# A change to a kernel

A Trainium2 kernel in raw Bass. Each change is traced through the code before it is run; then its result is given, and at the end why.

## The inputs

The reference program's inputs, by name, type and shape:

~~~text
x: float32 [4, 256, 512]
ctx_4096: float32 [4, 1601, 512]
mask_BxSxS2_ff0: float32 [4, 256, 1601]
L0_xattn_wq: float32 [512, 4096]
L0_xattn_wk: float32 [512, 1024]
L0_xattn_wv: float32 [512, 1024]
L0_xattn_wo: float32 [4096, 512]
L0_ffn_gate: float32 [8, 16]
L0_ffn_kernel: float32 [512, 512]
L0_ffn_bias: float32 [512]
L0_ffn_lora_A: float32 [16, 32, 512]
L0_ffn_lora_B: float32 [16, 512, 32]
L0_ffn_lora_A_shared: float32 [32, 512]
L0_ffn_lora_B_shared: float32 [512, 32]
~~~

## The kernel

This version passes the check below. Parts that the changes do not touch are left out, as marked.

~~~python
from contextlib import ExitStack
import concourse.bass as bass
import concourse.mybir as mybir
from concourse.alu_op_type import AluOpType as ALU
F32 = mybir.dt.float32
F32R = mybir.dt.float32r
ACT = mybir.ActivationFunctionType
AX = mybir.AxisListType
P = 128
BATCH, SQ, DM = 4, 256, 512
SK = 1601
HEADS, KVH, DH = 32, 8, 128
HPG = HEADS // KVH
DC = DM // P
QT = SQ // P
NT = BATCH * QT
HW = HPG * P
SKP = SK + 1
KTILES = -(-SK // P)
KREM = SK - (KTILES - 1) * P
KCH = [(0, 402, 402), (402, 400, 400), (802, 400, 400), (1202, 400, 399)]
NCH = len(KCH)
SCH = HPG * NCH
PARTS = [(0, 0), (0, 1), (1, 0)]
RING = 3
TV, TH = -(-KTILES // 4), KTILES + 1
TG = TV + 2 * TH
LORAS, RANK = 16, 32
EPS = 1e-5
# ... lines 30 to 34 left out
    PAIRS = KVH // 2
    with ExitStack() as ctx:
        sb = lambda name, shape, dt=F32: ctx.enter_context(nc.sbuf_tensor(name, shape, dt))
        ps = lambda name: ctx.enter_context(nc.psum_tensor(name, [P, 512], F32))
        ident = sb("q_ident", [P, P])
        xt = sb("q_x", [P, NT, DM])
        xn = sb("q_norm", [P, NT, DM])
        stats = sb("q_stats", [P, NT, 6])
        mean_var = sb("q_mean_var", [P, NT, 2])
        var_eps = sb("q_var_eps", [P, NT])
        minus_half = sb("q_minus_half", [P, NT])
        rstd = sb("q_rstd", [P, NT])
        cos_t = sb("q_cos", [P, 512])
        sin_t = sb("q_sin", [P, 512])
        xT_hl = sb("q_xT_hl", [P, 2, DC, NT * P], F32R)
        w_raw = sb("q_w_raw", [P, 2, DC, HW])
        w_hl = sb("q_w_hl", [P, 2, 2, DC, HW], F32R)
# ... lines 52 to 56 left out
        x_in, tab_in = sem("q_x_in"), sem("q_tab_in")
        w_in = [sem(f"q_w_in{i}") for i in range(2)]
        ident_set, ident_done, half_set = sem("q_ident_set"), sem("q_ident_done"), sem("q_half_set")
        stat_done, aggr_done, veps_done = sem("q_stat_done"), sem("q_aggr_done"), sem("q_veps_done")
        rstd_done, xn_done = sem("q_rstd_done"), sem("q_xn_done")
        t_filled, t_hi, t_lo = sem("q_t_filled"), sem("q_t_hi"), sem("q_t_lo")
        w_hi, w_lo = sem("q_w_hi"), sem("q_w_lo")
# ... lines 64 to 68 left out
        block = ctx.enter_context(nc.Block())
        @block.sync
        def _(sp):
            sp.dma_start(xt[:, :, :], x.rearrange("b (t p) d -> p (b t) d", p=P)).then_inc(x_in, 16)
            sp.dma_start(cos_t[:, :], cos_q).then_inc(tab_in, 16)
            sp.dma_start(sin_t[:, :], sin_q).then_inc(tab_in, 16)
            for s in range(2):
                sp.dma_start(w_raw[:, s, :, :], wq_v[:, :, s * HW:(s + 1) * HW]).then_inc(w_in[s], 16)
            def store(group, s):
                sp.wait_ge(q_lo, (group + 1) * CH + LO_CREDIT)
                sp.dma_start(q_scratch[bass.ds(group, 1), :, :, :].rearrange("o n p w -> p (o n) w").bitcast(F32),
                             q_out[:, s, :, :, :].rearrange("p n h w -> p n (h w)").bitcast(F32)).then_inc(q_stored[s], 16)
            with sp.Fori(0, PAIRS - 1) as pair:
                for s in range(2):
                    group = pair * 2 + s
                    sp.wait_ge(w_lo, group + 1)
                    sp.dma_start(w_raw[:, s, :, :], wq_v[:, :, bass.ds((group + 2) * HW, HW)]).then_inc(w_in[s], 16)
                    store(group, s)
            for s in range(2):
                store(KVH - 2 + s, s)
            for s in range(2):
                sp.wait_ge(q_stored[s], 16 * (PAIRS + 1))
# ... lines 91 to 123 left out
        def _(act):
            for s in range(2):
                act.sem_inc(q_stored[s], 16)
            def weights_hi(group, s, turn):
                act.wait_ge(w_in[s], 16 * (turn + 1))
                act.wait_ge(q_filled, (group - 1) * CH + FILLED_CREDIT)
                act.activation(w_hl[:, s, 0, :, :], w_raw[:, s, :, :], ACT.Copy).then_inc(w_hi, 1)
            def queries_hi(pair, s, last=False):
                group = pair * 2 + s
                act.wait_ge(q_stored[s], 16 * (pair + 1))
                for c in range(CH):
                    hh, tc = divmod(c, 2)
                    if c == CH // 2 and not last:
                        weights_hi(group + 1, 1 - s, pair + s)
                    act.wait_ge(q_sum, group * CH + c + 1)
                    act.activation(q_out[:, s, tc * 4:tc * 4 + 4, 0, hh * P:(hh + 1) * P],
                                   rot[:, c % 2, :].rearrange("p (n q) -> p n q", q=P), ACT.Copy).then_inc(q_hi, 1)
            weights_hi(0, 0, 0)
            for n in range(NT):
                act.wait_ge(t_filled, n + 1)
                act.activation(xT_hl[:, 0, :, n * P:(n + 1) * P],
                               t_bank[n % 2][:, :].rearrange("p (c q) -> p c q", q=P), ACT.Copy).then_inc(t_hi, 1)
            with act.Fori(0, PAIRS - 1) as pair:
                for s in range(2):
                    queries_hi(pair, s)
            queries_hi(PAIRS - 1, 0)
            queries_hi(PAIRS - 1, 1, last=True)
# ... lines 151 to 185 left out
        def _(pe):
            pe.sem_inc(q_filled, FILLED_CREDIT)
            pe.wait_ge(ident_done, 1)
            for n in range(NT):
                pe.wait_ge(xn_done, n + 1)
                if n >= 2:
                    pe.wait_ge(t_lo, n - 1)
                for c in range(DC):
                    last = pe.transpose(t_bank[n % 2][:, c * P:(c + 1) * P], xn[:, n, c * P:(c + 1) * P], ident[:, :])
                last.then_inc(t_filled, 1)
            pe.wait_ge(t_lo, NT)
            with pe.Fori(0, PAIRS) as pair:
                for s in range(2):
                    group = pair * 2 + s
                    pe.wait_ge(w_lo, group + 1)
                    for c in range(CH):
                        hh, tc = divmod(c, 2)
                        bank = q_bank[c % 4]
                        pe.wait_ge(q_mul, group * CH + c - 3 + MUL_CREDIT)
                        steps = [(a, b, k) for a, b in PARTS for k in range(DC)]
                        for a, b, k in steps:
                            last = pe.matmul(bank[:, :], w_hl[:, s, a, k, hh * P:(hh + 1) * P],
                                             xT_hl[:, b, k, tc * 512:(tc + 1) * 512],
                                             start=(a, b, k) == steps[0], stop=(a, b, k) == steps[-1])
                        last.then_inc(q_filled, 1)
def attention_stage(nc, sem, ctx_t, mask, wk, wv, cos_k, sin_k, q_scratch, o_scratch):
    with ExitStack() as ctx:
        sb = lambda name, shape, dt=F32: ctx.enter_context(nc.sbuf_tensor(name, shape, dt))
        ps = lambda name: ctx.enter_context(nc.psum_tensor(name, [P, 512], F32))
        ident = sb("a_ident", [P, P])
# ... lines 216 to 220 left out
        w_raw = sb("a_w_raw", [P, DC, DH])
# ... lines 222 to 244 left out
        ident_set, ident_done = sem("a_ident_set"), sem("a_ident_done")
# ... lines 246 to 250 left out
        w_in = sem("a_w_in")
        wk_hi, wk_lo, wv_hi, wv_lo = sem("a_wk_hi"), sem("a_wk_lo"), sem("a_wv_hi"), sem("a_wv_lo")
        p_filled, vT_done = sem("a_p_filled"), sem("a_vT_done")
        k_mul, k_sum, k_hi, k_lo = sem("a_k_mul"), sem("a_k_sum"), sem("a_k_hi"), sem("a_k_lo")
# ... lines 255 to 263 left out
        VOFF = [TV, 0]
# ... lines 265 to 269 left out
        EXP_PARTS = [(0, 802), (802, SK)]
# ... lines 271 to 291 left out
        block = ctx.enter_context(nc.Block())
        @block.sync
        def _(sp):
# ... lines 295 to 299 left out
            def load_w(w, g):
                sp.dma_start(w_raw[:, :, :], w.rearrange("(c p) n -> p c n", p=P)[:, :, bass.ds(g * DH, DH)]).then_inc(w_in, 16)
# ... lines 302 to 326 left out
            def head(b, g, hg, kind):
                T = t_base(hg)
# ... lines 329 to 361 left out
        def _(pool):
# ... lines 363 to 387 left out
            def head(b, g, hg, kind):
                T = t_base(hg)
# ... lines 390 to 401 left out
        def _(act):
# ... lines 403 to 411 left out
            def high(n, T, t, i):
                act.wait_ge(t_filled, T + i + 1)
                bank, j = t_bank[i % RING], i - VOFF[t]
                if j < -1:
                    act.activation(v_hl[:, 0, 4 * i:4 * i + 4, :], bank[:, :].rearrange("p (j d) -> p j d", d=DH),
                                   ACT.Copy).then_inc(t_hi, 1)
                elif j == -1:
                    act.activation(v_hl[0:KREM, 0, KTILES - 1, :], bank[0:KREM, 0:DH], ACT.Copy).then_inc(t_hi, 1)
                elif j < KTILES:
                    if j >= RING:
                        act.wait_ge(pv_done, n * KTILES + j - RING + 1)
                    rows = key_rows(j)
                    act.activation(pT_hl[0:rows, j % RING, 0, :], bank[0:rows, :], ACT.Copy).then_inc(t_hi, 1)
                else:
                    act.activation(inv_rows[:, :], bank[:, :], ACT.Copy).then_inc(t_hi, 1)
            def half(n, T, t, more, next_b, done=0):
# ... lines 428 to 460 left out
            def head(b, g, hg, kind):
                T = t_base(hg)
# ... lines 463 to 470 left out
        def _(dve):
            def read_scores(n, t, k):
                u, c = divmod(k, NCH)
                start, _, width = KCH[c]
# ... lines 475 to 482 left out
            def context(b, q):
                c, start, real = piece(q)
                dve.wait_ge(ctx_hi, b * PIECES + q + 1)
                dve.tensor_tensor(out=ctxT_hl[:, 1, c, start:start + real], in0=ctx_raw[:, q % 2, 0:real],
                                  in1=ctxT_hl[:, 0, c, start:start + real].bitcast(F32), op=ALU.subtract).then_inc(ctx_lo, 1)
            def low(T, t, i):
                dve.wait_ge(t_hi, T + i + 1)
                bank, j = t_bank[i % RING], i - VOFF[t]
                if j < -1:
                    high, dst = v_hl[:, 0, 4 * i:4 * i + 4, :], v_hl[:, 1, 4 * i:4 * i + 4, :]
                    src = bank[:, :].rearrange("p (j d) -> p j d", d=DH)
                elif j == -1:
                    high, dst = (v_hl[0:KREM, h, KTILES - 1, :] for h in range(2))
                    src = bank[0:KREM, 0:DH]
                else:
                    high, dst = (pT_hl[0:key_rows(j), j % RING, h, :] for h in range(2))
                    src = bank[0:key_rows(j), :]
                dve.tensor_tensor(out=dst, in0=src, in1=high.bitcast(F32), op=ALU.subtract).then_inc(t_lo, 1)
            def half(n, T, t, more, hg, b, next_b, done=0):
                for i in range(done, 2):
                    low(T, t, i)
                if more:
                    dve.wait_ge(mask_in[1 - t], 16 * ((next_b if t == 1 and next_b is not None else b) + 1))
                for i in range(STEPS[t]):
# ... lines 507 to 511 left out
                    if t == 0 and next_b is not None and i < PIECES:
                        context(next_b, i)
                    if i == SUM_AT:
                        dve.wait_ge(exp_done, (n + 1) * HPG * 2)
                        dve.tensor_tensor(out=row_sum[:, :], in0=part_sum[:, t, :, 0], in1=part_sum[:, t, :, 1],
                                          op=ALU.add).then_inc(sum_done, 1)
# ... lines 518 to 524 left out
            def keys(hg, T=None):
                for c, (start, width, _) in enumerate(KCH):
                    i = hg * NCH + c
                    if c == NCH - 1 and T is not None:
                        low(T, 1, 0)
                        low(T, 1, 1)
                    bank, r = p_bank[c % 2], c % 2
                    dve.wait_ge(p_filled, hg * 2 * NCH + c + 1)
                    if T is not None or c >= 2:
                        dve.wait_ge(k_lo, i - 1)
                    cols = slice(start, start + width)
                    dve.tensor_tensor(out=rot[0:64, r, 0:width], in0=bank[64:128, 0:width], in1=sin_t[64:128, cols], op=ALU.mult)
                    dve.tensor_tensor(out=rot[64:128, r, 0:width], in0=bank[0:64, 0:width], in1=sin_t[0:64, cols], op=ALU.mult)
                    dve.tensor_tensor(out=straight[:, r, 0:width], in0=bank[:, 0:width], in1=cos_t[:, cols], op=ALU.mult).then_inc(k_mul, 1)
                    dve.wait_ge(k_mul, i + 1)
                    dve.tensor_tensor(out=rot[:, r, 0:width], in0=rot[:, r, 0:width], in1=straight[:, r, 0:width],
                                      op=ALU.add).then_inc(k_sum, 1)
            def prologue():
                dve.sem_inc(s_read, READ_CREDIT)
                dve.sem_inc(t_lo, TURN_CREDIT)
# ... lines 545 to 551 left out
            def head(b, g, hg, kind):
                T = t_base(hg)
                next_b = b + 1 if kind == "next batch" else None
                half(hg * 2, T, 0, True, hg, b, next_b)
                if kind != "end":
                    keys(hg + 1, T + TV + TH)
                half(hg * 2 + 1, T + TV + TH, 1, kind != "end", hg, b, next_b, done=2 if kind != "end" else 0)
            over_heads(dve, prologue, head)
        @block.tensor
        def _(pe):
            def project(w_hl, bank, start, width):
                steps = [(a, b, k) for a, b in PARTS for k in range(DC)]
                for a, b, k in steps:
                    last = pe.matmul(bank[:, 0:width], w_hl[:, a, k, :], ctxT_hl[:, b, k, start:start + width],
                                     start=(a, b, k) == steps[0], stop=(a, b, k) == steps[-1])
                last.then_inc(p_filled, 1)
            def keys(hg, b, T=None):
                pe.wait_ge(wk_lo, hg + 1)
                pe.wait_ge(ctx_lo, (b + 1) * PIECES)
                for c, (start, width, _) in enumerate(KCH):
                    if c == NCH - 1 and T is not None:
# ... lines 573 to 577 left out
            def values(hg):
                pe.wait_ge(wv_lo, hg + 1)
                for c, (start, width, _) in enumerate(KCH):
# ... lines 581 to 585 left out
            def scores(n, t, k):
                u, c = divmod(k, NCH)
                start, width, _ = KCH[c]
                pe.wait_ge(s_read, n * SCH + k - 1 + READ_CREDIT)
                for i, (a, b) in enumerate(PARTS):
                    last = pe.matmul(s_bank[k % 2][:, 0:width], qT_hl[:, t, a, u * P:(u + 1) * P],
                                     kT_hl[:, b, start:start + width], start=i == 0, stop=i == 2)
                last.then_inc(s_filled, 1)
            def fill(n, T, t, i, hg):
                pe.wait_ge(t_lo, T + max(0, i - RING + 1))
                bank, j = t_bank[i % RING], i - VOFF[t]
                if j < 0:
                    tiles = range(4 * i, min(4 * i + 4, KTILES))
                    pe.wait_ge(vT_done, hg * NCH + sum(start < (tiles[-1] + 1) * P for start, _, _ in KCH))
                    for v in tiles:
                        rows = key_rows(v)
                        last = pe.transpose(bank[0:rows, (v % 4) * P:(v % 4 + 1) * P], vT[:, v * P:v * P + rows], ident[:, :])
                elif j < KTILES:
                    if j == 0:
                        pe.wait_ge(exp_done, (n + 1) * HPG * 2)
                    rows = key_rows(j)
                    for u in range(HPG):
                        last = pe.transpose(bank[0:rows, u * P:(u + 1) * P], probs[:, t, u, j * P:j * P + rows], ident[:, :])
                else:
                    pe.wait_ge(wide_done, n + 1)
                    for u in range(HPG):
                        last = pe.transpose(bank[:, u * P:(u + 1) * P], inv_wide[:, u, :], ident[:, :])
                last.then_inc(t_filled, 1)
            def half(n, T, t, more, hg, done=0):
                for i in range(done, 2):
                    fill(n, T, t, i, hg)
                for i in range(STEPS[t]):
                    if i + 2 <= STEPS[t]:
                        fill(n, T, t, i + 2, hg)
                    if more:
                        for k in chunks_at[t][i]:
                            if k == 0:
                                pe.wait_ge(q_in[1 - t], 16 * (hg + 1 + t))
                            if t == 1 and k < NCH:
                                pe.wait_ge(k_lo, (hg + 1) * NCH + k + 1)
                            scores(n + 1, 1 - t, k)
                    j = i - VOFF[t]
                    if j >= 0:
                        rows = key_rows(j)
                        pe.wait_ge(t_lo, T + i + 1)
                        for p, (a, b) in enumerate(PARTS):
                            last = pe.matmul(o_bank[:, :], v_hl[0:rows, a, j, :], pT_hl[0:rows, j % RING, b, :],
                                             start=j == 0 and p == 0, stop=j == KTILES - 1 and p == 2)
                        last.then_inc(pv_done, 1)
            def prologue():
                pe.sem_inc(t_filled, TURN_CREDIT)
                pe.wait_ge(ident_done, 1)
                pe.wait_ge(pad_set, 1)
                keys(0, 0)
                pe.wait_ge(q_in[0], 16)
                pe.wait_ge(k_lo, NCH)
                for k in range(SCH):
                    scores(0, 0, k)
            def head(b, g, hg, kind):
                T = t_base(hg)
                values(hg)
                half(hg * 2, T, 0, True, hg)
                if kind != "end":
# ... lines 649 to 656 stand in the diff
        w_hl = sb("p_w_hl", [P, 2, 2, HPG, DM], F32R)
# ... lines 658 to 795 stand in the diff
        def _(pool):
            pool.memset(ident[:, :], 0.0).then_inc(ident_set, 1)
            pool.memset(minus_half[:, :], -0.5).then_inc(half_set, 1)
# ... lines 799 to 846 stand in the diff
                dve.tensor_copy(diag[rows, :], ident[rows, rows]).then_inc(diag_done, 1)
            dve.wait_ge(diag_done, APK)
            dve.wait_ge(gates_in, 16 * APK)
# ... lines 850 to 931 stand in the diff
        sem = lambda name: ctx.enter_context(nc.semaphore(name))
        q_scratch = nc.dram_tensor("q_scratch", (KVH, NT, P, 2 * HW), F32R, kind="Internal").ap()
# ... lines 934 to 942 stand in the diff
    angle = np.arange(SKP, dtype=f)[None, :] * inv_freq[:, None]
    cos, sin = np.cos(angle.astype(np.float64)), np.sin(angle.astype(np.float64))
    cos, sin = np.concatenate([cos, cos]), np.concatenate([sin, -sin])
    scale = 1.0 / np.sqrt(float(DH))
    q = lambda a: np.tile(a[:, :SQ] * scale, (1, 512 // SQ)).astype(f)
    return q(cos), q(sin), cos.astype(f), sin.astype(f)
_INS = ["x", "ctx_4096", "mask_BxSxS2_ff0", "L0_xattn_wq", "L0_xattn_wk", "L0_xattn_wv", "L0_xattn_wo",
        "L0_ffn_gate", "L0_ffn_kernel", "L0_ffn_bias", "L0_ffn_lora_A", "L0_ffn_lora_B",
        "L0_ffn_lora_A_shared", "L0_ffn_lora_B_shared"]
_TABLES = ["cos_q", "sin_q", "cos_k", "sin_k"]
def kernel(**inputs):
    import numpy as np
    import concourse.bacc as bacc
    from concourse.bass_utils import run_bass_kernel_spmd
    nc = bacc.Bacc("TRN2", target_bir_lowering=False, num_devices=1)
# ... lines 958 to 960 left out
    for name, a in named:
        arrays[f"in_{name}"] = a
        args.append(nc.dram_tensor(f"in_{name}", a.shape, mybir.dt.from_np(a.dtype), kind="ExternalInput").ap())
    args.append(nc.dram_tensor("out", (BATCH, SQ, DM), F32, kind="ExternalOutput").ap())
    program(nc, *args)
    r = run_bass_kernel_spmd(nc, [arrays], core_ids=[0])
    return r.results[0]["out"]
~~~

## The check

Each version is built for the chip and then run in the instruction-level simulator with its race detector on. The run must end, and the outputs must be finite and agree with the reference within bounds. A version can fail by a data race, a semaphore race, a deadlock, NaN or inf, wrong values, a read of memory that it has not written, or a refusal by the build. The simulator fills memory that was never written with NaN and refuses most reads of bytes that still belong to an earlier tile.

## Change 1, to the kernel above

~~~diff
--- before.py
+++ after.py
@@ -649,8 +649,12 @@
                     keys(hg + 1, b + 1 if kind == "next batch" else b, T + TV + TH)
                 half(hg * 2 + 1, T + TV + TH, 1, kind != "end", hg, done=2 if kind != "end" else 0)
             over_heads(pe, prologue, head)
-def projection_stage(nc, sem, x, wo, o_scratch, x2):
-    PAIRS = KVH // 2
+def output_stage(nc, sem, x, wo, kern, bias, gate_t, lora_a, lora_b_t, a_shared_t, b_shared_t, o_scratch, out):
+    NK = LORAS * RANK // P
+    APK = P // RANK
+    ORDER = [4, 5, 6, 7, 0, 1, 2, 3]
+    HALF = NT // 2
+    LAST = KVH - 1
     with ExitStack() as ctx:
         sb = lambda name, shape, dt=F32: ctx.enter_context(nc.sbuf_tensor(name, shape, dt))
         w_raw = sb("p_w_raw", [P, 2, HPG, DM])
@@ -658,138 +662,88 @@
         o_raw = sb("p_o_raw", [P, 2, NT, HW])
         o_hl = sb("p_o_hl", [P, 2, 2, NT, HW], F32R)
         xt = sb("p_x", [P, NT, DM])
+        ident = sb("p_ident", [P, P])
+        diag = sb("p_diag", [P, RANK])
+        bias_rows = sb("p_bias", [P, DM])
+        gates = sb("p_gates", [P, NK, NT])
+        G = sb("p_G", [P, NK, NT, RANK])
+        asT_raw = sb("p_asT_raw", [P, DC, RANK])
+        bsT_raw = sb("p_bsT_raw", [RANK, DM])
+        asT_hl = sb("p_asT_hl", [P, 2, DC, RANK], F32R)
+        bsT_hl = sb("p_bsT_hl", [RANK, 2, DM], F32R)
+        aT_hl = sb("p_aT_hl", [P, 2, DC, NT * RANK], F32R)
+        bT_hl = sb("p_bT_hl", [P, 2, 2, DM], F32R)
+        stats = sb("p_stats", [P, NT, 6])
+        mean_var = sb("p_mean_var", [P, NT, 2])
+        var_eps = sb("p_var_eps", [P, NT])
+        minus_half = sb("p_minus_half", [P, 1])
+        rstd = sb("p_rstd", [P, NT])
+        a_raw = o_raw[:, 1, 0:HALF, :]
+        bT_raw = o_raw[:, 1, HALF:NT, :]
+        xn = o_raw[:, 0, :, :]
+        y = o_raw[:, 1, :, :]
+        xT_hl = o_hl[:, 0, :, :, :]
+        k_hl = w_hl[:, 0, :, :, :]
+        ax_hl = w_hl[:, 1, :, 0:2, :]
+        axs_hl = w_hl[0:RANK, 1, :, 2:4, :]
         acc = [ctx.enter_context(nc.psum_tensor(f"p_acc{n}", [P, DM], F32)) for n in range(NT)]
-        x_in = sem("p_x_in")
+        x_in, bias_in, gates_in, lora_in = sem("p_x_in"), sem("p_bias_in"), sem("p_gates_in"), sem("p_lora_in")
         w_in = [sem(f"p_w_in{s}") for s in range(2)]
         o_in = [sem(f"p_o_in{s}") for s in range(2)]
+        ident_set, ident_done, half_set, zeroed = sem("p_ident_set"), sem("p_ident_done"), sem("p_half_set"), sem("p_zeroed")
+        diag_done, G_done = sem("p_diag_done"), sem("p_G_done")
+        shared_hi, shared_lo = sem("p_shared_hi"), sem("p_shared_lo")
+        lora_filled, lora_hi, lora_lo = sem("p_lora_filled"), sem("p_lora_hi"), sem("p_lora_lo")
         w_hi, w_lo, o_hi, o_lo = sem("p_w_hi"), sem("p_w_lo"), sem("p_o_hi"), sem("p_o_lo")
-        group_done = sem("p_group_done")
-        x2_done = sem("p_x2_done")
-        GROUP_CREDIT = 2
-        wo_v = wo.rearrange("(g h p) n -> g p h n", p=P, h=HPG)
+        tile_done = sem("p_tile_done")
+        x2_done, stat_done, aggr_done, veps_done = sem("p_x2_done"), sem("p_stat_done"), sem("p_aggr_done"), sem("p_veps_done")
+        rstd_done, xn_done, xb_done = sem("p_rstd_done"), sem("p_xn_done"), sem("p_xb_done")
+        xT_filled, xT_hi, xT_lo = sem("p_xT_filled"), sem("p_xT_hi"), sem("p_xT_lo")
+        ax_filled, ax_hi, ax_lo = sem("p_ax_filled"), sem("p_ax_hi"), sem("p_ax_lo")
+        y_filled, y_done, stored = sem("p_y_filled"), sem("p_y_done"), sem("p_stored")
+        def lora_fills():
+            for i in range(2):
+                yield acc[i][:, :].rearrange("p (c m) -> p c m", c=2), [aT_hl[:, h, 2 * i:2 * i + 2, :] for h in range(2)]
+            for i in range(2):
+                yield acc[2 + i][:, :], [bT_hl[:, h, i, :] for h in range(2)]
+        def ax_fills(half):
+            for q in range(APK):
+                rows, cols = slice(q * RANK, (q + 1) * RANK), slice(q * P, (q + 1) * P)
+                yield acc[0][rows, cols], [ax_hl[rows, h, half, cols] for h in range(2)]
+            yield acc[1][0:RANK, :], [axs_hl[:, h, half, :] for h in range(2)]
+        AX_PARTS = APK + 1
+        Y_BANK = [2, 3, 4, 5, 6, 7, 0, 1]
         block = ctx.enter_context(nc.Block())
         @block.sync
         def _(sp):
-            def load(group, s):
-                sp.dma_start(w_raw[:, s, :, :], wo_v[bass.ds(group, 1), :, :, :].rearrange("o p h n -> (o p) h n")).then_inc(w_in[s], 16)
+            def load_w(src, s):
+                sp.dma_start(w_raw[:, s, :, :], src).then_inc(w_in[s], 16)
+            def load_group(group, s):
+                load_w(wo.rearrange("(g h p) n -> g p h n", p=P, h=HPG)[bass.ds(group, 1), :, :, :].rearrange("o p h n -> (o p) h n"), s)
                 sp.dma_start(o_raw[:, s, :, :], o_scratch[bass.ds(group, 1), :, :, :].rearrange("o n p w -> p (o n) w")).then_inc(o_in[s], 16)
-            for s in range(2):
-                load(s, s)
-            sp.dma_start(xt[:, :, :], x.rearrange("b (t p) d -> p (b t) d", p=P)).then_inc(x_in, 16)
-            with sp.Fori(0, PAIRS - 1) as pair:
-                for s in range(2):
-                    group = pair * 2 + s
-                    sp.wait_ge(w_lo, group + 1)
-                    sp.wait_ge(o_lo, group + 1)
-                    load(group + 2, s)
-        @block.scalar
-        def _(act):
-            with act.Fori(0, PAIRS) as pair:
-                for s in range(2):
-                    group = pair * 2 + s
-                    act.wait_ge(group_done, group - 1 + GROUP_CREDIT)
-                    act.wait_ge(w_in[s], 16 * (pair + 1))
-                    act.activation(w_hl[:, s, 0, :, :], w_raw[:, s, :, :], ACT.Copy).then_inc(w_hi, 1)
-                    act.wait_ge(o_in[s], 16 * (pair + 1))
-                    act.activation(o_hl[:, s, 0, :, :], o_raw[:, s, :, :], ACT.Copy).then_inc(o_hi, 1)
-        @block.gpsimd
-        def _(pool):
-            with pool.Fori(0, PAIRS) as pair:
-                for s in range(2):
-                    pool.wait_ge(w_hi, pair * 2 + s + 1)
-                    pool.tensor_tensor(out=w_hl[:, s, 1, :, :], in0=w_raw[:, s, :, :],
-                                       in1=w_hl[:, s, 0, :, :].bitcast(F32), op=ALU.subtract).then_inc(w_lo, 1)
-        @block.vector
-        def _(dve):
-            with dve.Fori(0, PAIRS) as pair:
-                for s in range(2):
-                    dve.wait_ge(o_hi, pair * 2 + s + 1)
-                    dve.tensor_tensor(out=o_hl[:, s, 1, :, :], in0=o_raw[:, s, :, :],
-                                      in1=o_hl[:, s, 0, :, :].bitcast(F32), op=ALU.subtract).then_inc(o_lo, 1)
-            dve.wait_ge(x_in, 16)
-            dve.wait_ge(group_done, KVH + GROUP_CREDIT)
-            for n in range(NT):
-                dve.tensor_tensor(out=x2[:, n, :], in0=acc[n][:, :], in1=xt[:, n, :], op=ALU.add).then_inc(x2_done, 1)
-            dve.wait_ge(x2_done, NT)
-        @block.tensor
-        def _(pe):
-            pe.sem_inc(group_done, GROUP_CREDIT)
-            def group(pair, s, first=False, final=False):
-                pe.wait_ge(w_lo, pair * 2 + s + 1)
-                pe.wait_ge(o_lo, pair * 2 + s + 1)
-                for hh in range(HPG):
-                    for n in range(NT):
-                        for i, (a, b) in enumerate(PARTS):
-                            last = pe.matmul(acc[n][:, :], o_hl[:, s, a, n, hh * P:(hh + 1) * P], w_hl[:, s, b, hh, :],
-                                             start=first and hh == 0 and i == 0, stop=final and hh == HPG - 1 and i == 2)
-                last.then_inc(group_done, 1)
-            group(0, 0, first=True)
-            group(0, 1)
-            with pe.Fori(1, PAIRS - 1) as pair:
-                for s in range(2):
-                    group(pair, s)
-            group(PAIRS - 1, 0)
-            group(PAIRS - 1, 1, final=True)
-def dense_stage(nc, sem, kern, bias, gate_t, lora_a, lora_b_t, a_shared_t, b_shared_t, x2, out):
-    NK = LORAS * RANK // P
-    APK = P // RANK
-    with ExitStack() as ctx:
-        sb = lambda name, shape, dt=F32: ctx.enter_context(nc.sbuf_tensor(name, shape, dt))
-        ident = sb("d_ident", [P, P])
-        diag = sb("d_diag", [P, RANK])
-        k_raw = sb("d_k_raw", [P, DC, DM])
-        k_hl = sb("d_k_hl", [P, 2, DC, DM], F32R)
-        bias_rows = sb("d_bias", [P, DM])
-        x2_bias = sb("d_x2_bias", [P, NT, DM])
-        a_raw = sb("d_a_raw", [P, NK, DM])
-        asT_raw = sb("d_asT_raw", [P, DC, RANK])
-        bsT_raw = sb("d_bsT_raw", [RANK, DM])
-        gates = sb("d_gates", [P, NK, NT])
-        G = sb("d_G", [P, NK, NT, RANK])
-        bT = sb("d_bT", [P, NK, DM])
-        asT_hl = sb("d_asT_hl", [P, 2, DC, RANK], F32R)
-        bs_hl = sb("d_bs_hl", [RANK, 2, DM], F32R)
-        aT_hl = sb("d_aT_hl", [P, 2, DC, NT * RANK], F32R)
-        b_hl = sb("d_b_hl", [P, 2, 2, DM], F32R)
-        stats = sb("d_stats", [P, NT, 6])
-        mean_var = sb("d_mean_var", [P, NT, 2])
-        var_eps = sb("d_var_eps", [P, NT])
-        minus_half = sb("d_minus_half", [P, NT])
-        rstd = sb("d_rstd", [P, NT])
-        xn = sb("d_norm", [P, NT, DM])
-        xT_hl = sb("d_xT_hl", [P, 2, DC, NT * P], F32R)
-        ax_hl = sb("d_ax_hl", [P, 2, NT, P], F32R)
-        axs_hl = sb("d_axs_hl", [RANK, 2, NT * P], F32R)
-        y = sb("d_y", [P, NT, DM])
-        bank = [ctx.enter_context(nc.psum_tensor(f"d_b{i}", [P, DM], F32)) for i in range(4)]
-        y_bank = [ctx.enter_context(nc.psum_tensor(f"d_y{i}", [P, DM], F32)) for i in range(4)]
-        lora_in, gates_in = sem("d_lora_in"), sem("d_gates_in")
-        k_in, bias_in = sem("d_k_in"), sem("d_bias_in")
-        ident_set, ident_done, half_set, zeroed = sem("d_ident_set"), sem("d_ident_done"), sem("d_half_set"), sem("d_zeroed")
-        diag_done, G_done = sem("d_diag_done"), sem("d_G_done")
-        k_hi, k_lo, xb_done = sem("d_k_hi"), sem("d_k_lo"), sem("d_xb_done")
-        stat_done, aggr_done, veps_done = sem("d_stat_done"), sem("d_aggr_done"), sem("d_veps_done")
-        rstd_done, xn_done = sem("d_rstd_done"), sem("d_xn_done")
-        shared_hi, shared_lo = sem("d_shared_hi"), sem("d_shared_lo")
-        filled, hi, lo = sem("d_filled"), sem("d_hi"), sem("d_lo")
-        y_filled, y_done, stored = sem("d_y_filled"), sem("d_y_done"), sem("d_stored")
-        F_AT, F_B, F_XT, F_AX, F_AXS = 0, 2, 4, 12, 14
-        block = ctx.enter_context(nc.Block())
-        @block.sync
-        def _(sp):
             for n in range(APK):
                 sp.dma_start(gates[n * RANK:(n + 1) * RANK, :, :],
                              gate_t.rearrange("(k n) b -> n k b", n=APK)[n:n + 1, :, :].to_broadcast([RANK, NK, NT])
                              ).then_inc(gates_in, 16)
-            sp.dma_start(bT[:, :, :], lora_b_t.rearrange("n r o -> (n r) o").rearrange("(k p) o -> p k o", p=P)).then_inc(lora_in, 16)
-            sp.dma_start(a_raw[:, :, :], lora_a.rearrange("n r i -> (n r) i").rearrange("(k p) i -> p k i", p=P)).then_inc(lora_in, 16)
+            sp.dma_start(a_raw, lora_a.rearrange("n r i -> (n r) i").rearrange("(k p) i -> p k i", p=P)).then_inc(lora_in, 16)
+            sp.dma_start(bT_raw, lora_b_t.rearrange("n r o -> (n r) o").rearrange("(k p) o -> p k o", p=P)).then_inc(lora_in, 16)
+            load_group(0, 0)
             sp.dma_start(asT_raw[:, :, :], a_shared_t.rearrange("(c p) r -> p c r", p=P)).then_inc(lora_in, 16)
             sp.dma_start(bsT_raw[:, :], b_shared_t).then_inc(lora_in, 16)
-            sp.dma_start(k_raw[:, :, :], kern.rearrange("(c p) n -> p c n", p=P)).then_inc(k_in, 16)
+            sp.wait_ge(lora_filled, 4)
+            load_group(1, 1)
+            sp.dma_start(xt[:, :, :], x.rearrange("b (t p) d -> p (b t) d", p=P)).then_inc(x_in, 16)
             sp.dma_start(bias_rows[:, :], bias.rearrange("(o n) -> o n", o=1).to_broadcast([P, DM])).then_inc(bias_in, 16)
+            with sp.Fori(0, KVH // 2 - 1) as pair:
+                for s in range(2):
+                    sp.wait_ge(w_lo, pair * 2 + s + 1)
+                    sp.wait_ge(o_lo, (pair * 2 + s + 1) * 2)
+                    load_group(pair * 2 + s + 2, s)
+            sp.wait_ge(w_lo, LAST)
+            load_w(kern.rearrange("(c p) n -> p c n", p=P), 0)
             out_v = out.rearrange("b (t p) d -> (b t) p d", p=P)
-            for n in range(NT):
-                sp.wait_ge(y_done, n + 1)
+            for i, n in enumerate(ORDER):
+                sp.wait_ge(y_done, i + 1)
                 sp.dma_start(out_v[n, :, :], y[:, n, :]).then_inc(stored, 16)
             sp.wait_ge(stored, 16 * NT)
         @block.gpsimd
@@ -799,48 +753,70 @@
             pool.wait_ge(ident_set, 1)
             pool.affine_select(out=ident[:, :], in_=ident[:, :], compare_op=ALU.not_equal, fill=1.0,
                                base=0, pattern=[[-1, P]], channel_multiplier=1).then_inc(ident_done, 1)
-            pool.memset(ax_hl[:, :, :, :].bitcast(F32), 0.0).then_inc(zeroed, 1)
             pool.wait_ge(half_set, 1)
-            pool.wait_ge(veps_done, 1)
-            pool.tensor_tensor(out=rstd[:, :], in0=var_eps[:, :], in1=minus_half[:, :], op=ALU.pow).then_inc(rstd_done, 1)
-            pool.wait_ge(k_hi, 1)
-            pool.tensor_tensor(out=k_hl[:, 1, :, :], in0=k_raw[:, :, :], in1=k_hl[:, 0, :, :].bitcast(F32), op=ALU.subtract).then_inc(k_lo, 1)
             pool.wait_ge(bias_in, 16)
-            for n in range(NT):
-                pool.tensor_tensor(out=x2_bias[:, n, :], in0=x2[:, n, :], in1=bias_rows[:, :], op=ALU.add).then_inc(xb_done, 1)
-        def drains():
-            for i in range(2):
-                yield F_AT + i, bank[(F_AT + i) % 4][:, :].rearrange("p (c m) -> p c m", c=2), [aT_hl[:, h, 2 * i:2 * i + 2, :] for h in range(2)]
-            for i in range(2):
-                yield F_B + i, bank[(F_B + i) % 4][:, :], [b_hl[:, h, i, :] for h in range(2)]
-            for n in range(NT):
-                yield F_XT + n, bank[(F_XT + n) % 4][:, :].rearrange("p (c q) -> p c q", q=P), [xT_hl[:, h, :, n * P:(n + 1) * P] for h in range(2)]
-            for i in range(2):
-                for q in range(APK):
-                    rows = slice(q * RANK, (q + 1) * RANK)
-                    yield F_AX + i, bank[(F_AX + i) % 4][rows, q * P:(q + 1) * P], [ax_hl[rows, h, 4 * i + q, :] for h in range(2)]
-            for i in range(2):
-                yield F_AXS + i, bank[(F_AXS + i) % 4][0:RANK, :], [axs_hl[:, h, 512 * i:512 * (i + 1)] for h in range(2)]
+            def add_bias(i):
+                pool.wait_ge(xn_done, i + 1)
+                n = ORDER[i]
+                pool.tensor_tensor(out=xt[:, n, :], in0=xt[:, n, :], in1=bias_rows[:, :], op=ALU.add).then_inc(xb_done, 1)
+            for i, n in enumerate(ORDER):
+                pool.wait_ge(veps_done, i + 1)
+                pool.tensor_tensor(out=rstd[:, n:n + 1], in0=var_eps[:, n:n + 1], in1=minus_half[:, :], op=ALU.pow).then_inc(rstd_done, 1)
+                if i >= 2:
+                    add_bias(i - 2)
+            pool.wait_ge(tile_done, KVH * NT)
+            pool.memset(ax_hl.bitcast(F32), 0.0).then_inc(zeroed, 1)
+            add_bias(NT - 2)
+            add_bias(NT - 1)
         @block.scalar
         def _(act):
-            act.wait_ge(k_in, 16)
-            act.activation(k_hl[:, 0, :, :], k_raw[:, :, :], ACT.Copy).then_inc(k_hi, 1)
+            def high(src, dst, done):
+                act.activation(dst, src, ACT.Copy).then_inc(done, 1)
+            def weights(group, s, turn, free=None):
+                if free is not None:
+                    act.wait_ge(tile_done, free)
+                act.wait_ge(w_in[s], 16 * (turn + 1))
+                high(w_raw[:, s, :, :], w_hl[:, s, 0, :, :], w_hi)
+            def heads(s, turn):
+                act.wait_ge(o_in[s], 16 * (turn + 1))
+                for tiles in (slice(HALF, NT), slice(0, HALF)):
+                    high(o_raw[:, s, tiles, :], o_hl[:, s, 0, tiles, :], o_hi)
+            weights(0, 0, 0)
+            heads(0, 0)
+            for i, (src, (dst, _)) in enumerate(lora_fills()):
+                act.wait_ge(lora_filled, i + 1)
+                high(src, dst, lora_hi)
             act.wait_ge(lora_in, 16 * 4)
-            act.activation(asT_hl[:, 0, :, :], asT_raw[:, :, :], ACT.Copy).then_inc(shared_hi, 1)
-            act.activation(bs_hl[:, 0, :], bsT_raw[:, :], ACT.Copy).then_inc(shared_hi, 1)
-            act.wait_ge(zeroed, 1)
-            for f, src, (high, _) in drains():
-                act.wait_ge(filled, f + 1)
-                act.activation(high, src, ACT.Copy).then_inc(hi, 1)
+            high(asT_raw[:, :, :], asT_hl[:, 0, :, :], shared_hi)
+            high(bsT_raw[:, :], bsT_hl[:, 0, :], shared_hi)
+            weights(1, 1, 0)
+            heads(1, 0)
+            with act.Fori(1, KVH // 2) as pair:
+                for s in range(2):
+                    weights(pair * 2 + s, s, pair, (pair * 2 + s - 1) * NT)
+                    heads(s, pair)
+            weights(KVH, 0, KVH // 2, LAST * NT)
+            for i, n in enumerate(ORDER):
+                act.wait_ge(xT_filled, i + 1)
+                high(acc[n][:, :], xT_hl[:, 0, n, :], xT_hi)
+                if i == HALF + 1:
+                    act.wait_ge(zeroed, 1)
+                    for p, (src, (dst, _)) in enumerate(ax_fills(1)):
+                        act.wait_ge(ax_filled, 1 + p // APK)
+                        high(src, dst, ax_hi)
+            for p, (src, (dst, _)) in enumerate(ax_fills(0)):
+                act.wait_ge(ax_filled, 3 + p // APK)
+                high(src, dst, ax_hi)
         @block.vector
         def _(dve):
-            for n in range(NT):
-                dve.bn_stats(stats[:, n, :], x2[:, n, :]).then_inc(stat_done, 1)
-            for n in range(NT):
-                dve.wait_ge(stat_done, n + 1)
-                dve.bn_aggr(mean_var[:, n, :], stats[:, n, :]).then_inc(aggr_done, 1)
-            dve.wait_ge(aggr_done, NT)
-            dve.tensor_scalar(var_eps[:, :], mean_var[:, :, 1], EPS, None, ALU.add).then_inc(veps_done, 1)
+            def low(raw, parts, done):
+                dve.tensor_tensor(out=parts[1], in0=raw, in1=parts[0].bitcast(F32), op=ALU.subtract).then_inc(done, 1)
+            def group(g, s):
+                dve.wait_ge(w_hi, g + 1)
+                low(w_raw[:, s, :, :], [w_hl[:, s, h, :, :] for h in range(2)], w_lo)
+                for i, tiles in enumerate((slice(HALF, NT), slice(0, HALF))):
+                    dve.wait_ge(o_hi, 2 * g + i + 1)
+                    low(o_raw[:, s, tiles, :], [o_hl[:, s, h, tiles, :] for h in range(2)], o_lo)
             dve.wait_ge(ident_done, 1)
             for n in range(APK):
                 rows = slice(n * RANK, (n + 1) * RANK)
@@ -850,82 +826,146 @@
             dve.tensor_tensor(out=G[:, :, :, :].rearrange("p k b r -> p (k b) r"),
                               in0=gates[:, :, :].rearrange("p k b -> p (k b)").unsqueeze(2).to_broadcast([P, NK * NT, RANK]),
                               in1=diag[:, :].unsqueeze(1).to_broadcast([P, NK * NT, RANK]), op=ALU.mult).then_inc(G_done, 1)
+            group(0, 0)
+            for i, (src, parts) in enumerate(lora_fills()):
+                dve.wait_ge(lora_hi, i + 1)
+                low(src, parts, lora_lo)
             dve.wait_ge(shared_hi, 2)
-            dve.tensor_tensor(out=asT_hl[:, 1, :, :], in0=asT_raw[:, :, :], in1=asT_hl[:, 0, :, :].bitcast(F32), op=ALU.subtract).then_inc(shared_lo, 1)
-            dve.tensor_tensor(out=bs_hl[:, 1, :], in0=bsT_raw[:, :], in1=bs_hl[:, 0, :].bitcast(F32), op=ALU.subtract).then_inc(shared_lo, 1)
-            dve.wait_ge(rstd_done, 1)
-            for n in range(NT):
-                dve.tensor_scalar(xn[:, n, :], x2[:, n, :], mean_var[:, n, 0:1], rstd[:, n:n + 1],
+            low(asT_raw[:, :, :], [asT_hl[:, h, :, :] for h in range(2)], shared_lo)
+            low(bsT_raw[:, :], [bsT_hl[:, h, :] for h in range(2)], shared_lo)
+            group(1, 1)
+            with dve.Fori(1, KVH // 2) as pair:
+                for s in range(2):
+                    group(pair * 2 + s, s)
+            def norm_start(i):
+                n = ORDER[i]
+                dve.wait_ge(tile_done, LAST * NT + i + 1)
+                dve.tensor_tensor(out=xt[:, n, :], in0=acc[n][:, :], in1=xt[:, n, :], op=ALU.add).then_inc(x2_done, 1)
+                dve.wait_ge(x2_done, i + 1)
+                dve.bn_stats(stats[:, n, :], xt[:, n, :]).then_inc(stat_done, 1)
+                dve.wait_ge(stat_done, i + 1)
+                dve.bn_aggr(mean_var[:, n, :], stats[:, n, :]).then_inc(aggr_done, 1)
+                dve.wait_ge(aggr_done, i + 1)
+                dve.tensor_scalar(var_eps[:, n:n + 1], mean_var[:, n, 1:2], EPS, None, ALU.add).then_inc(veps_done, 1)
+            def norm_end(i):
+                n = ORDER[i]
+                dve.wait_ge(rstd_done, i + 1)
+                dve.tensor_scalar(xn[:, n, :], xt[:, n, :], mean_var[:, n, 0:1], rstd[:, n:n + 1],
                                   ALU.subtract, ALU.mult).then_inc(xn_done, 1)
-            for i, (f, src, (high, low)) in enumerate(drains()):
-                dve.wait_ge(hi, i + 1)
-                ins = dve.tensor_tensor(out=low, in0=src, in1=high.bitcast(F32), op=ALU.subtract)
-                if f not in (F_AX, F_AX + 1) or (i - F_AX) % APK == APK - 1:
-                    ins.then_inc(lo, 1)
-            for n in range(NT):
-                dve.wait_ge(y_filled, n + 1)
-                dve.wait_ge(xb_done, n + 1)
-                dve.tensor_tensor(out=y[:, n, :], in0=y_bank[n % 4][:, :], in1=x2_bias[:, n, :], op=ALU.add).then_inc(y_done, 1)
+            def turned_low(i):
+                n = ORDER[i]
+                dve.wait_ge(xT_hi, i + 1)
+                low(acc[n][:, :], [xT_hl[:, h, n, :] for h in range(2)], xT_lo)
+            def ax_low(half, first):
+                for p, (src, parts) in enumerate(ax_fills(half)):
+                    dve.wait_ge(ax_hi, first + p + 1)
+                    low(src, parts, ax_lo)
+            dve.wait_ge(x_in, 16)
+            for i in range(NT + 3):
+                if i < NT:
+                    norm_start(i)
+                if 1 <= i < NT + 1:
+                    norm_end(i - 1)
+                if i == NT:
+                    dve.wait_ge(w_hi, KVH + 1)
+                    low(w_raw[:, 0, :, :], [k_hl[:, h, :, :] for h in range(2)], w_lo)
+                if i >= 3:
+                    turned_low(i - 3)
+                    if i - 3 == HALF + 1:
+                        ax_low(1, 0)
+            ax_low(0, AX_PARTS)
+            for i, n in enumerate(ORDER):
+                dve.wait_ge(y_filled, i + 1)
+                dve.wait_ge(xb_done, i + 1)
+                dve.tensor_tensor(out=y[:, n, :], in0=acc[Y_BANK[i]][:, :], in1=xt[:, n, :], op=ALU.add).then_inc(y_done, 1)
         @block.tensor
         def _(pe):
-            def free(f):
-                if f >= 4:
-                    pe.wait_ge(lo, f - 3)
             def three(dst, stationary, moving, start=True, stop=True):
                 for i, (a, b) in enumerate(PARTS):
                     last = pe.matmul(dst, stationary(a), moving(b), start=start and i == 0, stop=stop and i == 2)
                 return last
-            pe.wait_ge(ident_done, 1)
-            pe.wait_ge(lora_in, 16 * 4)
+            def tile(g, s, i, first=False, final=False):
+                n = ORDER[i]
+                if i == 0:
+                    pe.wait_ge(w_lo, g + 1)
+                if i % HALF == 0:
+                    pe.wait_ge(o_lo, 2 * g + 1 + i // HALF)
+                if first and i == HALF:
+                    pe.wait_ge(lora_lo, 4)
+                for hh in range(HPG):
+                    last = three(acc[n][:, :], lambda h: o_hl[:, s, h, n, hh * P:(hh + 1) * P],
+                                 lambda h: w_hl[:, s, h, hh, :], start=first and hh == 0, stop=final and hh == HPG - 1)
+                last.then_inc(tile_done, 1)
+            def turn(i):
+                n = ORDER[i]
+                pe.wait_ge(xn_done, i + 1)
+                for c in range(DC):
+                    last = pe.transpose(acc[n][:, c * P:(c + 1) * P], xn[:, n, c * P:(c + 1) * P], ident[:, :])
+                last.then_inc(xT_filled, 1)
+            def ax(half, turned, drained):
+                pe.wait_ge(xT_lo, turned)
+                if drained:
+                    pe.wait_ge(ax_lo, drained)
+                tiles = slice(half * HALF, (half + 1) * HALF)
+                for c in range(DC):
+                    last = three(acc[0][:, :], lambda h: aT_hl[:, h, c, half * P:(half + 1) * P],
+                                 lambda h: xT_hl[:, h, tiles, c * P:(c + 1) * P], start=c == 0, stop=c == DC - 1)
+                last.then_inc(ax_filled, 1)
+                for c in range(DC):
+                    last = three(acc[1][0:RANK, :], lambda h: asT_hl[:, h, c, :],
+                                 lambda h: xT_hl[:, h, tiles, c * P:(c + 1) * P], start=c == 0, stop=c == DC - 1)
+                last.then_inc(ax_filled, 1)
+            def results(i):
+                n, bank = ORDER[i], acc[Y_BANK[i]]
+                if i == 0:
+                    pe.wait_ge(w_lo, KVH + 1)
+                pe.wait_ge(xT_lo, NT)
+                if Y_BANK[i] < 2:
+                    pe.wait_ge(ax_lo, 2 * AX_PARTS)
+                for c in range(DC):
+                    three(bank[:, :], lambda h: xT_hl[:, h, n, c * P:(c + 1) * P], lambda h: k_hl[:, h, c, :],
+                          start=c == 0, stop=False)
+                half, cols = n // HALF, slice(n % HALF * P, (n % HALF + 1) * P)
+                pe.wait_ge(ax_lo, AX_PARTS * (i // HALF + 1))
+                three(bank[:, :], lambda h: ax_hl[:, h, half, cols], lambda h: bT_hl[:, h, half, :], start=False, stop=False)
+                last = three(bank[:, :], lambda h: axs_hl[:, h, half, cols], lambda h: bsT_hl[:, h, :], start=False)
+                last.then_inc(y_filled, 1)
+            pe.wait_ge(lora_in, 16 * 2)
             pe.wait_ge(G_done, 1)
             for i in range(2):
-                free(F_AT + i)
                 for cc in range(2):
                     c = 2 * i + cc
                     for k in range(NK):
-                        last = pe.matmul(bank[(F_AT + i) % 4][:, cc * 256:(cc + 1) * 256], a_raw[:, k, c * P:(c + 1) * P],
+                        last = pe.matmul(acc[i][:, cc * 256:(cc + 1) * 256], a_raw[:, k, c * P:(c + 1) * P],
                                          G[:, k, :, :].rearrange("p b r -> p (b r)"), start=k == 0, stop=k == NK - 1)
-                last.then_inc(filled, 1)
+                last.then_inc(lora_filled, 1)
             for i in range(2):
-                free(F_B + i)
                 for k in range(NK):
-                    last = pe.matmul(bank[(F_B + i) % 4][:, :], G[:, k, i * APK:(i + 1) * APK, :].rearrange("p b r -> p (b r)"),
-                                     bT[:, k, :], start=k == 0, stop=k == NK - 1)
-                last.then_inc(filled, 1)
-            for n in range(NT):
-                pe.wait_ge(xn_done, n + 1)
-                free(F_XT + n)
-                for c in range(DC):
-                    last = pe.transpose(bank[(F_XT + n) % 4][:, c * P:(c + 1) * P], xn[:, n, c * P:(c + 1) * P], ident[:, :])
-                last.then_inc(filled, 1)
-            for i in range(2):
-                pe.wait_ge(lo, F_XT + 4 * i + 4)
-                free(F_AX + i)
-                for c in range(DC):
-                    last = three(bank[(F_AX + i) % 4][:, :], lambda h: aT_hl[:, h, c, i * P:(i + 1) * P],
-                                 lambda h: xT_hl[:, h, c, 512 * i:512 * (i + 1)], start=c == 0, stop=c == DC - 1)
-                last.then_inc(filled, 1)
-            for i in range(2):
-                free(F_AXS + i)
-                for c in range(DC):
-                    last = three(bank[(F_AXS + i) % 4][0:RANK, :], lambda h: asT_hl[:, h, c, :],
-                                 lambda h: xT_hl[:, h, c, 512 * i:512 * (i + 1)], start=c == 0, stop=c == DC - 1)
-                last.then_inc(filled, 1)
-            pe.wait_ge(k_lo, 1)
+                    last = pe.matmul(acc[2 + i][:, :], G[:, k, i * APK:(i + 1) * APK, :].rearrange("p b r -> p (b r)"),
+                                     bT_raw[:, k, :], start=k == 0, stop=k == NK - 1)
+                last.then_inc(lora_filled, 1)
+            for s in range(2):
+                for i in range(NT):
+                    tile(s, s, i, first=s == 0)
+            with pe.Fori(1, KVH // 2 - 1) as pair:
+                for s in range(2):
+                    for i in range(NT):
+                        tile(pair * 2 + s, s, i)
+            for i in range(NT):
+                tile(LAST - 1, 0, i)
+            for i in range(NT):
+                tile(LAST, 1, i, final=True)
+                if i >= 2:
+                    turn(i - 2)
             pe.wait_ge(shared_lo, 2)
-            for n in range(NT):
-                if n >= 4:
-                    pe.wait_ge(y_done, n - 3)
-                if n == 0:
-                    pe.wait_ge(lo, F_AXS + 1)
-                if n == 4:
-                    pe.wait_ge(lo, F_AXS + 2)
-                tile = slice(n * P, (n + 1) * P)
-                for c in range(DC):
-                    three(y_bank[n % 4][:, :], lambda h: xT_hl[:, h, c, tile], lambda h: k_hl[:, h, c, :], start=c == 0, stop=False)
-                three(y_bank[n % 4][:, :], lambda h: ax_hl[:, h, n, :], lambda h: b_hl[:, h, n // 4, :], start=False, stop=False)
-                last = three(y_bank[n % 4][:, :], lambda h: axs_hl[:, h, tile], lambda h: bs_hl[:, h, :], start=False)
-                last.then_inc(y_filled, 1)
+            ax(1, HALF + 2, 0)
+            turn(NT - 2)
+            turn(NT - 1)
+            for i in range(HALF - 2):
+                results(i)
+            ax(0, NT, AX_PARTS)
+            for i in range(HALF - 2, NT):
+                results(i)
 def program(nc, x, ctx_t, mask, wq, wk, wv, wo, gate_t, kern, bias, lora_a, lora_b_t, a_shared_t, b_shared_t,
             cos_q, sin_q, cos_k, sin_k, out):
     with ExitStack() as ctx:
@@ -934,9 +974,7 @@
         o_scratch = nc.dram_tensor("o_scratch", (KVH, NT, P, HW), F32, kind="Internal").ap()
         query_stage(nc, sem, x, wq, cos_q, sin_q, q_scratch)
         attention_stage(nc, sem, ctx_t, mask, wk, wv, cos_k, sin_k, q_scratch, o_scratch)
-        x2 = ctx.enter_context(nc.sbuf_tensor("x2", [P, NT, DM], F32))
-        projection_stage(nc, sem, x, wo, o_scratch, x2)
-        dense_stage(nc, sem, kern, bias, gate_t, lora_a, lora_b_t, a_shared_t, b_shared_t, x2, out)
+        output_stage(nc, sem, x, wo, kern, bias, gate_t, lora_a, lora_b_t, a_shared_t, b_shared_t, o_scratch, out)
 def rotary_tables(np):
     f = np.float32
     inv_freq = f(1.0) / np.power(f(10000.0), np.arange(0, DH, 2, dtype=f) / f(DH))
~~~

### Trace

1. Hunks in order.
 - Setup: `projection_stage` and `dense_stage` merge into `output_stage`. New aliases: `a_raw`, `bT_raw`, `y` on `o_raw` slot 1; `xn` on `o_raw` slot 0; `xT_hl` on `o_hl` slot 0; `k_hl`, `ax_hl`, `axs_hl` on `w_hl`. Eight banks `acc[0..7]` serve every step.
 - Sync: gates, then four DMAs on `lora_in` around `load_group(0, 0)`; slot 1 after `lora_filled`; kern into `w_raw` slot 0; stores in `ORDER`.
 - Pool: per-tile `rstd`, bias into `xt`, zeroing of `ax_hl`.
 - Scalar: high parts, `w_hi`, `o_hi`, `lora_hi`, `xT_hi`, `ax_hi`.
 - Vector: low parts, norm pipeline, final add.
 - Tensor: LoRA products, `tile`, `turn`, `ax`, `results`.
 - `program`: `x2` goes, one call remains.

2. Space. In KiB per partition: `w_raw` 16, `w_hl` 32, `o_raw` 32, `o_hl` 64, `xt` 16, G 4, `aT_hl` 8, `bT_hl` 8, `bsT_hl` 4, with about 7 for the rest: near 191. That is well below the usable 208. PSUM is eight banks of 2 KiB, exactly full.

3. Alias shapes. NK = 16*32/128 = 4 and APK = 4. `a_raw` is [128, 4, 512], as `a_raw[:, k, c * P:(c + 1) * P]` needs. `k_hl` is [128, 2, 4, 512]; `ax_hl` is [128, 2, 2, 512]; `axs_hl` takes partitions 0..31 and rows 2:4, disjoint from `ax_hl`'s 0:2.

4. Who writes `a_raw` and `bT_raw` before their first read? On sync: `a_raw` and `bT_raw`, each `.then_inc(lora_in, 16)`; then `load_group(0, 0)`; then `asT_raw` and `bsT_raw`, again `.then_inc(lora_in, 16)`. No wait stands between the four; the first wait on that queue is `sp.wait_ge(lora_filled, 4)`, after all of them. The tensor engine begins with `pe.wait_ge(lora_in, 16 * 2)`. Four increments of 16 are thus in flight toward a wait for 32. Can the value reach 32 without the first two? `asT_raw` is 4*32*4 = 512 bytes per partition and `bsT_raw` covers 32 partitions, against 1 MiB each for `a_raw` and `bT_raw`. The Trainium skill's DMA page states that completion is not FIFO per issuing engine and that two DMAs in flight sharing one semaphore can satisfy an intermediate wait before the earlier one has fully landed.

5. Does another wait close it? The next line is `pe.wait_ge(G_done, 1)`, which covers `gates_in` and `diag_done` but not `lora_in`; gates are on a different semaphore. `act.wait_ge(lora_in, 16 * 4)` stands on another engine, after the `lora_filled` waits, so it comes later than the reads. Nothing orders the small DMAs after the wait: their issue does not depend on the tensor engine. The removed code waited `lora_in, 16 * 4`, the full total, which no subset can meet. So the wait for 32 can be met by different sets of increments, and the `a_raw` read is then not ordered by it. This stays open.

6. Slot 1 reuse. `load_group(1, 1)` overwrites `a_raw` and `bT_raw` after `lora_filled` 4, which is the last LoRA matmul reading them. Closed.

7. Weight and head turns. `load_group(pair * 2 + s + 2, s)` waits `w_lo` g+1 and `o_lo` 2(g+1); at pair 0, s 0 these are 1 and 2; at pair 2, s 1 they are 6 and 12. `weights(g, ...)` waits `tile_done` (g-1)*8: group 2 waits 8, group 7 waits 48, the kern turn waits 56, which is groups 0..6 complete. `w_in[0]` sees one load in flight per turn, and kern is the fifth, 80. Closed.

8. Banks at the start. Group 0 starts at `acc[4..7]`, which LoRA does not use; at i = 4 it waits `lora_lo` 4 before `acc[0]`. Matmuls in `acc[i]` halves use two starts in one bank, but the first half is finished when the second starts. Closed.

9. Norm pipeline. `norm_start(i)` waits 56+i+1; tile i of group 7 is done and its bank is read into `xt`. `turn(i)` overwrites the bank only after `xn_done` i+1, later than that read. `xn` on `o_raw` slot 0: group 6's raw was read by both engines before `o_lo` 14, which preceded group 7. `xT_hl` on `o_hl` slot 0 is written after `xT_filled`, behind group 6's matmuls. Closed.

10. Is there a cycle around `ax`? The vector engine does `turned_low(5)` at trip 8, after `norm_end(7)`, so `xn_done` is 8. The scalar engine at i = 5 sends `xT_hi` 6, then waits `zeroed` and `ax_filled`. Pool zeroes after `tile_done` 64 and needs only `xn_done` up to 6 before. `ax(1, 6, 0)` gets `xT_lo` 6, fills `acc[0]` and `acc[1]`; draining gives `ax_lo` 5. `turn(6)` and `turn(7)` then run, and `results(0)` waits `xT_lo` 8 and `w_lo` 9. `ax(0, 8, 5)` reuses the drained banks; the last two results in banks 0 and 1 wait `ax_lo` 10. No cycle.

11. Remaining operands. `ax_hl` rows start at multiples of 32; the scalar and vector reads of `acc[0]` that can overlap fall in different quadrants, which the Trainium skill's PSUM page says do not collide. Pool touches SBUF only. `add_bias(i)` waits `xn_done`, so the norm's read of `xt` is over, and the final add waits `xb_done`. The tensor engine's use of `ident` is covered through `G_done`, `diag_done` and `ident_done`. The stores wait `y_done` in the same `ORDER`, and the last wait is for all eight.

12. Weighing. Everything else closes; the partial wait on `lora_in` does not. It stands at the first tensor instruction of the stage. The direct form is a wait for 32 with 64 outstanding on one semaphore, which the detector should report as a semaphore race; an unordered `a_raw` read is its consequence. The forecast is a semaphore race.

Verdict before the run: it fails with a semaphore race (chance of passing: 7 in 100).

### Result

The version failed with a semaphore race.

~~~text
SemaphoreRace: PE (I-7389) waits for semaphore $165 p_lora_in >= 32, which can be met by SP (I-6962) (incremented it to 16), SP (I-6963) (incremented it to 32) and also by SP (I-6966) (incremented it to 48), SP (I-6967) (incremented it to 64): on hardware the wait may pass after either.
~~~

## Trying a fix

Step 4 found it: the tensor engine's `p_lora_in >= 32`; SP's I-6962 and I-6963 would be `a_raw` and `bT_raw`, I-6966 and I-6967 `asT_raw` and `bsT_raw`. The repair must count all four; raising the wait to 64 needs no new semaphore.

~~~diff
--- before.py
+++ after.py
@@ -931,5 +931,5 @@
                 last = three(bank[:, :], lambda h: axs_hl[:, h, half, cols], lambda h: bsT_hl[:, h, :], start=False)
                 last.then_inc(y_filled, 1)
-            pe.wait_ge(lora_in, 16 * 2)
+            pe.wait_ge(lora_in, 16 * 4)
             pe.wait_ge(G_done, 1)
             for i in range(2):
~~~

Only four DMAs increment `lora_in`, so 64 is its total and no subset meets it. All four are issued before SP's first wait, `lora_filled` 4, so the tensor engine cannot deadlock against SP. The scalar engine already waits for 64. The first LoRA product now also depends on the two small loads. No space or count changes. The remaining risk is a fault that this race hid in the later alias turns; steps 6 to 11 were rechecked and show none. Chance of passing: 88 in 100.

The patched version passed the check.

The run confirms that the wait for 64 removes the race and ends without deadlock; the patched version was not run on a chip. The patch cures the fault with more order than needed: the LoRA products read neither `asT_raw` nor `bsT_raw`, yet now wait for both. It gives up the early start that the change's wait for the first two loads was meant to allow. The try's sentence that the repair must count all four is too strong. Two loads of `asT_raw` and `bsT_raw` on a semaphore of their own, with the scalar engine waiting for both semaphores, would make 32 the total of `lora_in` and keep the early start.

## Why change 1 failed

The rule, from the message and the Trainium skill's DMA page: a wait does not tell which DMAs landed when it is below the total of the increments that can arrive before it passes. An increment ordered after the wait, or after the increments that the wait counts, does not add to that total. Before the change, the tensor engine waited for all four loads with `pe.wait_ge(lora_in, 16 * 4)`.

A chip could be harmed too (not run): the DMA page says completion is not FIFO per issuing engine and records stale reads with a shared semaphore, so a LoRA matmul could read `a_raw` or `bT_raw` before it has fully landed.

The trace in hindsight. Steps 4 and 5 decided it. Step 5 left open whether the wait holds, and the first run settled it. Step 10 has one false word: pool "needs only `xn_done` up to 6 before" zeroing. It also runs `pool.wait_ge(veps_done, i + 1)` up to 8, besides `half_set`, `bias_in` and `tile_done` 64. The conclusion of no cycle stands, since `norm_start(7)` precedes `ax_low(1, 0)` on the vector queue. The patched version passed with all those waits in place.

To carry over. When a change alters a wait on a DMA semaphore or the DMAs that increment it, add up every increment, landed or in flight, that is ordered neither after the wait nor after the increments the wait counts. If the sum exceeds the count, the wait does not identify which DMAs landed.
